# Two-layer compressed interaction network, summed over the embedding dimension

A Trainium2 kernel in raw Bass, and a series of changes to it. Each change is traced through the code, then its result is given.

The kernel splits the 16384 columns of x into 32 chunks of 512 and runs one turn per chunk after a starting turn -1, with layer 0 of a later chunk interleaved with layer 1 of the current one. In `broadcast`, TensorE replicates rows of `x_half` through the 0/1 table `sel` into three PSUM slots of `bc`; VectorE multiplies them by `x_left` or `h`. A product is then contracted directly (NATIVE) or split by ScalarE into `prod_hi` and by VectorE or GPSIMD into `prod_lo`, and `contract` accumulates it with `w`, or with `w_hi` and `w_lo`, into `acc0` or `acc1`. ScalarE applies bias and ReLU, and VectorE reduces groups of 32 columns into `y0` and `y1`. Counting semaphores order the engines: `done` gives the number of pairs finished up to a place, and `last_user` finds the earlier holder of a ring slot.

## The reference

~~~python
import numpy as np
import jax
import jax.numpy as jnp
def _softmax(x, axis=-1):
    return jax.nn.softmax(x, axis=axis)
def _gelu(x):
    return jax.nn.gelu(x, approximate=True)
def _silu(x):
    return jax.nn.silu(x)
def _sigmoid(x):
    return jax.nn.sigmoid(x)
def _layernorm(x, axis=-1, eps=1e-05):
    m = jnp.mean(x, axis=axis, keepdims=True)
    v = jnp.var(x, axis=axis, keepdims=True)
    return (x - m) / jnp.sqrt(v + eps)
def _scatter_add(tgt, idx, src, axis=0):
    return tgt.at[idx].add(src)
def _segment_sum(src, seg, n):
    return jax.ops.segment_sum(src, seg, n)
kernel_name = 'mk_rec_standalone_d1_rec_r8_242de6'
def setup_inputs(seed: int=0):
    np.random.seed(seed)
    _w = jnp.asarray
    def _rec_inputs():
        import jax
        import jax.numpy as jnp
        _rk = jax.random.key(seed)
        r_x = -0.000718957 + 1.00057 * jax.random.normal(jax.random.fold_in(_rk, 1), (512, 40, 32), jnp.float32)
        return r_x
    r_x = _rec_inputs()
    def _L0_rec_setup():
        import jax, jax.numpy as jnp
        import numpy as np
        B, F0, D = (256, 40, 32)
        LAYER0, LAYER1 = (128, 128)
        key = jax.random.key(seed)
        k1, k2, k3 = jax.random.split(key, 3)
        x = jax.random.normal(k1, (B, F0, D), dtype=jnp.float32)
        W0 = jax.random.normal(k2, (F0, F0, LAYER0), dtype=jnp.float32) * 0.05
        b0 = jnp.zeros((LAYER0,), dtype=jnp.float32)
        W1 = jax.random.normal(k3, (F0, LAYER0 // 2, LAYER1), dtype=jnp.float32) * 0.05
        b1 = jnp.zeros((LAYER1,), dtype=jnp.float32)
        return {'x': x, 'W0': W0, 'b0': b0, 'W1': W1, 'b1': b1}
    _L0_rec_all = _L0_rec_setup()
    _L0_rec_in = {k: v for k, v in _L0_rec_all.items() if k in ('W0', 'b0', 'W1', 'b1')}
    del _L0_rec_all
    return {'r_x': r_x, 'L0_rec_W0': _L0_rec_in['W0'], 'L0_rec_b0': _L0_rec_in['b0'], 'L0_rec_W1': _L0_rec_in['W1'], 'L0_rec_b1': _L0_rec_in['b1']}
def reference(r_x, L0_rec_W0, L0_rec_b0, L0_rec_W1, L0_rec_b1):
    import jax
    import jax.numpy as jnp
    def _L0_rec_ref(x, W0, b0, W1, b1):
        import jax, jax.numpy as jnp
        import numpy as np
        B, F0, D = (256, 40, 32)
        LAYER0, LAYER1 = (128, 128)
        h0 = jax.nn.relu(jnp.einsum('bid,bjd,ijs->bsd', x, x, W0) + b0[None, :, None])
        half = LAYER0 // 2
        next_hidden, direct0 = (h0[:, :half, :], h0[:, half:, :])
        direct1 = jax.nn.relu(jnp.einsum('bid,bjd,ijs->bsd', x, next_hidden, W1) + b1[None, :, None])
        result = jnp.concatenate([direct0, direct1], axis=1)
        return jnp.sum(result, axis=-1)
    y = _L0_rec_ref(r_x, L0_rec_W0, L0_rec_b0, L0_rec_W1, L0_rec_b1)
    return y
_drawn_inputs = setup_inputs
def setup_inputs(seed=0):
    import zlib
    import numpy as np
    out = dict(_drawn_inputs(seed))
    spreads = {'L0_rec_b0': (0.0, 0.312), 'L0_rec_b1': (0.0, 0.1)}
    factors = {}
    for name, (base, spread) in spreads.items():
        noise = np.random.default_rng([zlib.crc32(name.encode()), seed]).standard_normal(out[name].shape)
        drawn = base * np.exp(spread * noise) if base else spread * noise
        out[name] = jnp.asarray(drawn.astype(out[name].dtype))
    for name, factor in factors.items():
        out[name] = (out[name] * factor).astype(out[name].dtype)
    return out
~~~

## The kernel

This version passes the check below.

~~~python
from contextlib import ExitStack
import numpy as np
import concourse.bass as bass
from concourse import mybir
B, F, D = 512, 40, 32
S0, S1 = 128, 128
HALF = S0 // 2
N = B * D
NC = 512
CHUNKS = N // NC
BC = NC // D
XR = 2 * F
ROT = 128 // F
K0 = ROT * F
T0 = (F // 2 + 1) // ROT
K1 = 128
T1 = F * HALF // K1
T = T0 + T1
POOL, DVE, NATIVE = "pool", "dve", "native"
LAG = 5
RING = 3
BC_SLOTS, PROD_SLOTS, HI_SLOTS, LO_SLOTS = 3, 6, 14, 7
def _0(i, mode=DVE):
    return (0, tuple(t for t in (2 * i, 2 * i + 1) if t < T0), mode, 2 if i < 2 else 1)
def _1(i, mode=POOL):
    return (1, (2 * i, 2 * i + 1), mode, 0)
FULL = [_0(2), _1(0), _1(1), _0(3), _1(2, DVE), _1(3), _1(4), _1(5), _0(0), _1(6), _1(7), _0(1), _1(8), _1(9)]
PLACES = len(FULL)
START = [_0(i, NATIVE)[:3] + (1,) for i in range(4)] + [_0(0), _0(1)]
PHASES = {
    "first": [None] * (PLACES - len(START)) + START,
    "full": FULL,
    "late": [p if p[3] < 2 else None for p in FULL],
    "last": [p if p[3] < 1 else None for p in FULL],
}
PHASE_OF = {-1: "first", CHUNKS - 2: "late", CHUNKS - 1: "last"}
WAYS = (POOL, DVE, NATIVE)
def phase_of(c):
    return PHASE_OF.get(c, "full") if isinstance(c, int) else "full"
def counted(phase, k, ways):
    return sum(p is not None and p[2] in ways for p in PHASES[phase][:k])
def done(c, k=PLACES, ways=WAYS):
    if isinstance(c, int):
        return sum(counted(phase_of(b), PLACES, ways) for b in range(-1, c)) + counted(phase_of(c), k, ways)
    before = counted("first", PLACES, ways) + counted("full", k, ways)
    return counted("full", PLACES, ways) * c + before
def slot(u, k, slots):
    return ((1 + u) % RING * PLACES + k) % slots
def last_user(c, k, slots, ways):
    while True:
        k -= slots
        if k < 0:
            c, k = c - 1, k + PLACES
        if isinstance(c, int) and c < -1:
            return None
        pair = PHASES[phase_of(c)][k]
        if pair is not None and pair[2] in ways:
            return c, k, pair[2]
def rows_of(layer):
    return K1 if layer else K0
def sel_tables():
    sel = np.zeros((XR, T, 128), np.float32)
    for half in range(2):
        for t in range(T0):
            for p in range(K0):
                sel[2 * ((p // ROT + ROT * t + p % ROT) % F) + half, t, p] = 1
        for t in range(T1):
            for p in range(K1):
                sel[2 * (2 * t + p // HALF) + half, T0 + t, p] = 1
    p = np.arange(128)
    flags = np.stack([p % 2 == 1, p % ROT > 0, p % ROT < ROT - 1], 1).astype(np.float32)
    return sel, flags
def build(nc, xT, w0_ij, w0_ji, w1, sel_dram, columns_dram, yT):
    f32, f32r = mybir.dt.float32, mybir.dt.float32r
    ALU, ACT = mybir.AluOpType, mybir.ActivationFunctionType
    AX = mybir.AxisListType.X
    with ExitStack() as ctx:
        def sb(name, shape, dt=f32):
            return ctx.enter_context(nc.sbuf_tensor(name, shape, dt))
        def ps(name, shape):
            return ctx.enter_context(nc.psum_tensor(name, shape, f32))
        def sem(name):
            return ctx.enter_context(nc.semaphore(name))
        w = sb("w", [128, T, S0])
        w_hi = sb("w_hi", [128, T, S0], f32r)
        w_lo = sb("w_lo", [128, T, S0], f32r)
        sel = sb("sel", [XR, T, 128], f32r)
        columns = sb("columns", [128, 6])
        is_low, rotated, short = (columns[:, i:i + 1] for i in range(3))
        bias0, bias0h, bias1 = (columns[:, i:i + 1] for i in range(3, 6))
        x_rows = sb("x_rows", [XR, RING, NC])
        x_cut = sb("x_cut", [XR, NC], f32r)
        x_half = sb("x_half", [XR, RING, NC], f32r)
        x_left = sb("x_left", [128, RING, NC])
        outputs = sb("outputs", [128, 3, RING, NC])
        h = outputs[:, 0]
        direct0 = outputs[:, 1]
        direct1 = outputs[:, 2]
        prod = sb("prod", [128, PROD_SLOTS, 2, NC])
        prod_hi = sb("prod_hi", [128, HI_SLOTS, 2, NC], f32r)
        prod_lo = sb("prod_lo", [128, LO_SLOTS, 2, NC], f32r)
        y0 = sb("y0", [128, B])
        y1 = sb("y1", [128, B])
        flat = outputs[:].rearrange("p o i n -> p (o i n)")
        sel_in = flat[:XR, :T * 128].rearrange("p (t s) -> p t s", s=128)
        w0_back = flat[:, T * 128:(T + T0) * 128].rearrange("p (t s) -> p t s", s=S0)
        bc = ps("bc", [128, BC_SLOTS, 2, NC])
        acc0 = ps("acc0", [128, NC])
        acc1 = ps("acc1", [128, NC])
        columns_loaded, sel0_loaded, sel1_loaded = sem("columns_loaded"), sem("sel0_loaded"), sem("sel1_loaded")
        w0_loaded, w1_loaded = sem("w0_loaded"), sem("w1_loaded")
        x_rows_loaded = [sem(f"x_rows_loaded{i}") for i in range(RING)]
        x_left_loaded = [sem(f"x_left_loaded{i}") for i in range(RING)]
        sel_ready = sem("sel_ready")
        w0_summed = sem("w0_summed")
        w_hi_ready = sem("w_hi_ready")
        w_lo_ready = sem("w_lo_ready")
        x_cut_ready = sem("x_cut_ready")
        x_half_ready = sem("x_half_ready")
        bc_ready = sem("bc_ready")
        prod_ready = sem("prod_ready")
        hi_ready = sem("hi_ready")
        pool_lo_ready = sem("pool_lo_ready")
        dve_lo_ready = sem("dve_lo_ready")
        pair_done = sem("pair_done")
        h_ready = sem("h_ready")
        direct0_ready = sem("direct0_ready")
        direct1_ready = sem("direct1_ready")
        y_ready = sem("y_ready")
        y_stored = sem("y_stored")
        block = ctx.enter_context(nc.Block())
        def turns(engine, turn):
            turn(-1, -2, 0)
            turn(0, -1, 0)
            loops = (CHUNKS - 3) // RING
            with engine.Fori(0, loops) as it:
                for u in range(RING):
                    turn(it * RING + (1 + u), u, it)
            for c in range(1 + RING * loops, CHUNKS):
                turn(c, (c - 1) % RING, (c - 1) // RING)
        def ring(u, ahead=0):
            return (1 + u + ahead) % RING
        def filling(u, it, ahead):
            return it + ((1 + u + ahead) // RING + 1)
        def has_layer0(c):
            return not isinstance(c, int) or -1 <= c < CHUNKS - 1
        def layer0_end(c):
            return 1 + max(k for k, p in enumerate(PHASES[phase_of(c)])
                           if p is not None and p[0] == 0 and p[3] == 1)
        def at(c, place):
            return PLACES - 1 if isinstance(c, int) and c == -1 else place
        def has_before(c):
            return not isinstance(c, int) or c >= 1
        def makes_x(c):
            return not isinstance(c, int) or -1 <= c < CHUNKS - 3
        def wait_halves_free(engine, c, k, slots):
            user = last_user(c, k, slots, (POOL, DVE))
            if user is not None:
                engine.wait_ge(pair_done, done(user[0], user[1] + 1))
        @block.sync
        def _(sp):
            def load_chunk(c, i):
                x_of = xT[:, bass.ds(c * NC, NC)].unsqueeze(1)
                sp.dma_start(x_rows[:, i, :], x_of.broadcast_to([F, 2, NC])).then_inc(x_rows_loaded[i], 16)
                sp.dma_start(x_left[:K0, i, :], x_of.broadcast_to([F, ROT, NC])).then_inc(x_left_loaded[i], 16)
            sp.dma_start(columns[:], columns_dram).then_inc(columns_loaded, 16)
            load_chunk(0, 0)
            sp.dma_start(sel_in[:, :T0, :], sel_dram[:, :T0, :]).then_inc(sel0_loaded, 16)
            load_chunk(1, 1)
            sp.dma_start(sel_in[:, T0:, :], sel_dram[:, T0:, :]).then_inc(sel1_loaded, 16)
            load_chunk(2, 2)
            def refill(c, i):
                sp.wait_ge(x_half_ready, c - (RING - 1))
                sp.wait_ge(prod_ready, done(c - (RING + 1)))
                load_chunk(c, i)
            loops = (CHUNKS - RING - 1) // RING
            refill(RING, 0)
            with sp.Fori(0, loops) as it:
                for u in range(RING):
                    refill(it * RING + (RING + 1 + u), (1 + u) % RING)
            for c in range(RING + 1 + RING * loops, CHUNKS):
                refill(c, c % RING)
            sp.wait_ge(y_ready, 1)
            sp.dma_start(yT[:HALF, :], y0[HALF:, :]).then_inc(y_stored, 16)
            sp.dma_start(yT[HALF:, :], y1[:]).then_inc(y_stored, 16)
            sp.wait_ge(y_stored, 32)
        @block.gpsimd
        def _(pool):
            def halve(c, i):
                pool.wait_ge(x_cut_ready, c + 1)
                nc.gpsimd.tensor_tensor(x_half[:, i, :], x_rows[:, i, :], x_cut[:].bitcast(f32),
                                        ALU.subtract).then_inc(x_half_ready, 1)
            halve(0, 0)
            pool.wait_ge(w_hi_ready, 1)
            nc.gpsimd.tensor_tensor(w_lo[:K0, :T0, :], w[:K0, :T0, :], w_hi[:K0, :T0, :].bitcast(f32),
                                    ALU.subtract).then_inc(w_lo_ready, 1)
            halve(1, 1)
            pool.wait_ge(w_hi_ready, 2)
            nc.gpsimd.tensor_tensor(w_lo[:, T0:, :], w[:, T0:, :], w_hi[:, T0:, :].bitcast(f32),
                                    ALU.subtract).then_inc(w_lo_ready, 1)
            def turn(c, u, it):
                for k, pair in enumerate(PHASES[phase_of(c)]):
                    if pair is not None and pair[2] == POOL:
                        p, hi, lo = slot(u, k, PROD_SLOTS), slot(u, k, HI_SLOTS), slot(u, k, LO_SLOTS)
                        pool.wait_ge(hi_ready, done(c, k + 1, (POOL, DVE)))
                        wait_halves_free(pool, c, k, LO_SLOTS)
                        nc.gpsimd.tensor_tensor(prod_lo[:, lo], prod[:, p], prod_hi[:, hi].bitcast(f32),
                                                ALU.subtract).then_inc(pool_lo_ready, 1)
                    if k == X_AT and makes_x(c):
                        if has_before(c) or c == 0:
                            pool.wait_ge(bc_ready, done(c))
                        halve(c + 3, ring(u, 3))
            turns(pool, turn)
        @block.scalar
        def _(act):
            act.dma_start(w[:K0, :T0, :], w0_ij).then_inc(w0_loaded, 16)
            act.dma_start(w0_back[:K0], w0_ji).then_inc(w0_loaded, 16)
            act.dma_start(w[:, T0:, :], w1).then_inc(w1_loaded, 16)
            def cut(c, i, times):
                act.wait_ge(x_rows_loaded[i], times * 16)
                if not isinstance(c, int) or c > 0:
                    act.wait_ge(x_half_ready, c)
                nc.scalar.activation(x_cut[:], x_rows[:, i, :], ACT.Copy, scale=is_low[:XR]).then_inc(x_cut_ready, 1)
            act.wait_ge(columns_loaded, 16)
            cut(0, 0, 1)
            act.wait_ge(sel0_loaded, 16)
            nc.scalar.copy(sel[:, :T0, :], sel_in[:, :T0, :]).then_inc(sel_ready, 1)
            act.wait_ge(w0_summed, 1)
            nc.scalar.copy(w_hi[:K0, :T0, :], w[:K0, :T0, :]).then_inc(w_hi_ready, 1)
            cut(1, 1, 1)
            act.wait_ge(sel1_loaded, 16)
            nc.scalar.copy(sel[:, T0:, :], sel_in[:, T0:, :]).then_inc(sel_ready, 1)
            act.wait_ge(w1_loaded, 16)
            nc.scalar.copy(w_hi[:, T0:, :], w[:, T0:, :]).then_inc(w_hi_ready, 1)
            def read_acc0(c, i, pairs):
                act.wait_ge(pair_done, pairs)
                nc.scalar.activation(h[:HALF, i, :], acc0[:HALF, :], ACT.Relu, bias=bias0h[:HALF])
                nc.scalar.activation(h[HALF:, i, :], acc0[:HALF, :], ACT.Relu, bias=bias0h[HALF:]).then_inc(h_ready, 1)
                nc.scalar.activation(direct0[HALF:, i, :], acc0[HALF:, :], ACT.Relu, bias=bias0[HALF:]).then_inc(direct0_ready, 1)
            def read_acc1(c, i):
                act.wait_ge(pair_done, done(c))
                nc.scalar.activation(direct1[:, i, :], acc1[:], ACT.Relu, bias=bias1).then_inc(direct1_ready, 1)
            def turn(c, u, it):
                for k, pair in enumerate(PHASES[phase_of(c)]):
                    if pair is not None and pair[2] != NATIVE:
                        layer, tiles, mode, ahead = pair
                        rows, nt, hi = rows_of(layer), len(tiles), slot(u, k, HI_SLOTS)
                        act.wait_ge(prod_ready, done(c, k + 1))
                        wait_halves_free(act, c, k, HI_SLOTS)
                        of = bc[:rows, slot(u, k, BC_SLOTS), :nt, :] if mode == DVE else prod[:rows, slot(u, k, PROD_SLOTS), :nt, :]
                        nc.scalar.copy(prod_hi[:rows, hi, :nt, :], of).then_inc(hi_ready, 1)
                    if k == ACC1_AT and has_before(c):
                        read_acc1(c - 1, ring(u, -1))
                    if k == at(c, ACC0_AT) and has_layer0(c):
                        read_acc0(c + 1, ring(u, 1), done(c, layer0_end(c)))
                    if k == X_AT and makes_x(c):
                        cut(c + 3, ring(u, 3), filling(u, it, 3))
                if isinstance(c, int) and c == CHUNKS - 1:
                    read_acc1(c, ring(u))
            turns(act, turn)
        @block.vector
        def _(dve):
            dve.wait_ge(w0_loaded, 32)
            dve.wait_ge(columns_loaded, 16)
            for t, flag in ((0, rotated), (T0 - 1, short)):
                nc.vector.scalar_tensor_tensor(w[:K0, t, :], w0_back[:K0, t, :], flag[:K0],
                                               w[:K0, t, :], ALU.mult, ALU.add)
            nc.vector.tensor_tensor(w[:K0, 1:T0 - 1, :], w[:K0, 1:T0 - 1, :], w0_back[:K0, 1:T0 - 1, :],
                                    ALU.add).then_inc(w0_summed, 1)
            dve.wait_ge(w0_summed, 1)
            def reduce0(c, i):
                dve.wait_ge(direct0_ready, c + 1)
                nc.vector.tensor_reduce(y0[HALF:, bass.ds(c * BC, BC)],
                                        direct0[HALF:, i, :].rearrange("p (b d) -> p b d", d=D), AX, ALU.add)
            def reduce1(c, i):
                dve.wait_ge(direct1_ready, c + 1)
                return nc.vector.tensor_reduce(y1[:, bass.ds(c * BC, BC)],
                                               direct1[:, i, :].rearrange("p (b d) -> p b d", d=D), AX, ALU.add)
            def low(c, u, k, layer, tiles):
                rows, nt, hi, lo = rows_of(layer), len(tiles), slot(u, k, HI_SLOTS), slot(u, k, LO_SLOTS)
                dve.wait_ge(hi_ready, done(c, k + 1, (POOL, DVE)))
                wait_halves_free(dve, c, k, LO_SLOTS)
                nc.vector.tensor_tensor(prod_lo[:rows, lo, :nt, :], bc[:rows, slot(u, k, BC_SLOTS), :nt, :],
                                        prod_hi[:rows, hi, :nt, :].bitcast(f32), ALU.subtract).then_inc(dve_lo_ready, 1)
            def turn(c, u, it):
                places = PHASES[phase_of(c)]
                owed = None
                for k, pair in enumerate(places):
                    if pair is not None:
                        layer, tiles, mode, ahead = pair
                        rows, nt, i = rows_of(layer), len(tiles), ring(u, ahead)
                        b, p = slot(u, k, BC_SLOTS), slot(u, k, PROD_SLOTS)
                        dve.wait_ge(bc_ready, done(c, k + 1))
                        if layer == 0 and tiles[0] == 0:
                            dve.wait_ge(x_left_loaded[i], filling(u, it, ahead) * 16)
                        if layer == 1 and tiles[0] == 0:
                            dve.wait_ge(h_ready, c + 1)
                        if mode != DVE:
                            user = last_user(c, k, PROD_SLOTS, (POOL, NATIVE))
                            if user is not None and user[2] == POOL:
                                dve.wait_ge(pool_lo_ready, done(user[0], user[1] + 1, (POOL,)))
                            elif user is not None:
                                dve.wait_ge(pair_done, done(user[0], user[1] + 1))
                        fixed = (h if layer else x_left)[:rows, i, :].unsqueeze(1).broadcast_to([rows, nt, NC])
                        to = bc[:rows, b, :nt, :] if mode == DVE else prod[:rows, p, :nt, :]
                        nc.vector.tensor_tensor(to, bc[:rows, b, :nt, :], fixed, ALU.mult).then_inc(prod_ready, 1)
                    if owed is not None:
                        low(c, u, owed, *places[owed][:2])
                    owed = k if pair is not None and pair[2] == DVE else None
                    if owed is not None and (k + 1 == PLACES or places[k + 1] is None):
                        low(c, u, owed, *places[owed][:2])
                        owed = None
                    if k == at(c, REDUCE0_AT) and has_layer0(c):
                        reduce0(c + 1, ring(u, 1))
                    if k == REDUCE1_AT and has_before(c):
                        reduce1(c - 1, ring(u, -1))
                if isinstance(c, int) and c == CHUNKS - 1:
                    reduce1(c, ring(u)).then_inc(y_ready, 1)
            turns(dve, turn)
        @block.tensor
        def _(pe):
            def broadcast(c, u, k):
                pair = PHASES[phase_of(c)][k]
                if pair is None:
                    return
                layer, tiles, mode, ahead = pair
                i, b = ring(u, ahead), slot(u, k, BC_SLOTS)
                if layer == 0 and tiles[0] == 0:
                    pe.wait_ge(x_half_ready, c + ahead + 1)
                if isinstance(c, int) and c == 0 and layer == 1 and tiles[0] == 0:
                    pe.wait_ge(sel_ready, 2)
                user = last_user(c, k, BC_SLOTS, WAYS)
                if user is not None and user[2] == DVE:
                    pe.wait_ge(dve_lo_ready, done(user[0], user[1] + 1, (DVE,)))
                elif user is not None:
                    pe.wait_ge(prod_ready, done(user[0], user[1] + 1))
                for e, t in enumerate(tiles):
                    last = nc.tensor.matmul(bc[:rows_of(layer), b, e, :], sel[:, layer * T0 + t, :rows_of(layer)],
                                            x_half[:, i, :], start=True, stop=True)
                last.then_inc(bc_ready, 1)
            def contract(c, u, k):
                pair = PHASES[phase_of(c)][k]
                if pair is None:
                    return
                layer, tiles, mode, ahead = pair
                rows, acc = rows_of(layer), acc1 if layer else acc0
                p, hi, lo = slot(u, k, PROD_SLOTS), slot(u, k, HI_SLOTS), slot(u, k, LO_SLOTS)
                first, final = tiles[0] == 0, tiles[-1] == (T1 if layer else T0) - 1
                if first and layer == 0:
                    if isinstance(c, int) and c + ahead == 0:
                        pe.wait_ge(w0_summed, 1)
                    else:
                        pe.wait_ge(direct0_ready, c + ahead)
                    if isinstance(c, int) and c + ahead == 1:
                        pe.wait_ge(w_lo_ready, 1)
                if first and layer == 1:
                    if isinstance(c, int) and c == 0:
                        pe.wait_ge(w_lo_ready, 2)
                    else:
                        pe.wait_ge(direct1_ready, c)
                if mode == NATIVE:
                    pe.wait_ge(prod_ready, done(c, k + 1))
                    for e, t in enumerate(tiles):
                        last = nc.tensor.matmul(acc[:], w[:rows, layer * T0 + t, :], prod[:rows, p, e, :],
                                                start=(first and e == 0), stop=(final and e == len(tiles) - 1))
                else:
                    pe.wait_ge(hi_ready, done(c, k + 1, (POOL, DVE)))
                    for e, t in enumerate(tiles):
                        nc.tensor.matmul(acc[:], w_hi[:rows, layer * T0 + t, :], prod_hi[:rows, hi, e, :],
                                         start=(first and e == 0), stop=False)
                        nc.tensor.matmul(acc[:], w_lo[:rows, layer * T0 + t, :], prod_hi[:rows, hi, e, :],
                                         start=False, stop=False)
                    lo_ready = pool_lo_ready if mode == POOL else dve_lo_ready
                    pe.wait_ge(lo_ready, done(c, k + 1, (mode,)))
                    for e, t in enumerate(tiles):
                        last = nc.tensor.matmul(acc[:], w_hi[:rows, layer * T0 + t, :], prod_lo[:rows, lo, e, :],
                                                start=False, stop=(final and e == len(tiles) - 1))
                last.then_inc(pair_done, 1)
            pe.wait_ge(sel_ready, 1)
            def turn(c, u, it):
                start = PLACES - len(START) if isinstance(c, int) and c == -1 else 0
                for k in range(start, start + LAG if start else 0):
                    broadcast(c, u, k)
                for k in range(start, PLACES):
                    if k + LAG < PLACES:
                        broadcast(c, u, k + LAG)
                    elif not isinstance(c, int) or c < CHUNKS - 1:
                        broadcast(c + 1, u + 1, k + LAG - PLACES)
                    contract(c, u, k)
            turns(pe, turn)
ACC1_AT = 3
ACC0_AT = 8
REDUCE1_AT = 6
REDUCE0_AT = 10
X_AT = 11
def kernel(r_x, L0_rec_W0, L0_rec_b0, L0_rec_W1, L0_rec_b1):
    import concourse.bacc as bacc
    from concourse.bass_utils import run_bass_kernel_spmd
    f32 = mybir.dt.float32
    x, w0, w1 = np.asarray(r_x), np.asarray(L0_rec_W0), np.asarray(L0_rec_W1)
    p, q = np.ogrid[:K0, :T0]
    i = p // ROT + 0 * q
    j = (i + ROT * q + p % ROT) % F
    sel, flags = sel_tables()
    b0, b1 = np.asarray(L0_rec_b0), np.asarray(L0_rec_b1)
    arrays = {
        "x_dram": np.ascontiguousarray(x.transpose(1, 0, 2).reshape(F, N)),
        "w0_ij_dram": np.ascontiguousarray(w0[i, j]),
        "w0_ji_dram": np.ascontiguousarray(w0[j, i]),
        "w1_dram": np.ascontiguousarray(w1.reshape(T1, K1, S1).transpose(1, 0, 2)),
        "sel_dram": sel,
        "columns_dram": np.concatenate([flags, np.stack([b0, np.tile(b0[:HALF], 2), b1], 1)], 1),
    }
    nc = bacc.Bacc("TRN2", target_bir_lowering=False, num_devices=1)
    d = {k: nc.dram_tensor(k, v.shape, f32, kind="ExternalInput").ap() for k, v in arrays.items()}
    y = nc.dram_tensor("y_dram", (S0 - HALF + S1, B), f32, kind="ExternalOutput").ap()
    build(nc, d["x_dram"], d["w0_ij_dram"], d["w0_ji_dram"], d["w1_dram"], d["sel_dram"],
          d["columns_dram"], y)
    r = run_bass_kernel_spmd(nc, [arrays], core_ids=[0])
    return np.ascontiguousarray(r.results[0]["y_dram"].T)
~~~

## The check

Each version is built for the chip and then run in the instruction-level simulator with its race detector on. The run must end, and the outputs must be finite and agree with the reference within bounds. A version can fail by a data race (a PSUM bank conflict among them), a semaphore race, a deadlock, NaN or inf, wrong values, a read of memory that it has not written, or a refusal by the build. The simulator fills memory that was never written with NaN and refuses most reads of bytes that still belong to an earlier tile.

## Change 1, to the kernel above

~~~diff
--- before.py
+++ after.py
@@ -24,7 +24,7 @@
     return (0, tuple(t for t in (2 * i, 2 * i + 1) if t < T0), mode, 2 if i < 2 else 1)
 def _1(i, mode=POOL):
     return (1, (2 * i, 2 * i + 1), mode, 0)
-FULL = [_0(2), _1(0), _1(1), _0(3), _1(2, DVE), _1(3), _1(4), _1(5), _0(0), _1(6), _1(7), _0(1), _1(8), _1(9)]
+FULL = [_0(2), _1(0), _1(1), _0(3), _1(2), _1(3), _1(4), _1(5), _0(0), _1(6), _1(7), _0(1), _1(8), _1(9, NATIVE)]
 PLACES = len(FULL)
 START = [_0(i, NATIVE)[:3] + (1,) for i in range(4)] + [_0(0), _0(1)]
 PHASES = {
@@ -276,12 +276,12 @@
                 dve.wait_ge(direct1_ready, c + 1)
                 return nc.vector.tensor_reduce(y1[:, bass.ds(c * BC, BC)],
                                                direct1[:, i, :].rearrange("p (b d) -> p b d", d=D), AX, ALU.add)
-            def low(c, u, k, layer, tiles):
-                rows, nt, hi, lo = rows_of(layer), len(tiles), slot(u, k, HI_SLOTS), slot(u, k, LO_SLOTS)
+            def low(c, u, k, tiles):
+                nt, hi, lo = len(tiles), slot(u, k, HI_SLOTS), slot(u, k, LO_SLOTS)
                 dve.wait_ge(hi_ready, done(c, k + 1, (POOL, DVE)))
                 wait_halves_free(dve, c, k, LO_SLOTS)
-                nc.vector.tensor_tensor(prod_lo[:rows, lo, :nt, :], bc[:rows, slot(u, k, BC_SLOTS), :nt, :],
-                                        prod_hi[:rows, hi, :nt, :].bitcast(f32), ALU.subtract).then_inc(dve_lo_ready, 1)
+                nc.vector.tensor_tensor(prod_lo[:K0, lo, :nt, :], bc[:K0, slot(u, k, BC_SLOTS), :nt, :],
+                                        prod_hi[:K0, hi, :nt, :].bitcast(f32), ALU.subtract).then_inc(dve_lo_ready, 1)
             def turn(c, u, it):
                 places = PHASES[phase_of(c)]
                 owed = None
@@ -305,10 +305,10 @@
                         to = bc[:rows, b, :nt, :] if mode == DVE else prod[:rows, p, :nt, :]
                         nc.vector.tensor_tensor(to, bc[:rows, b, :nt, :], fixed, ALU.mult).then_inc(prod_ready, 1)
                     if owed is not None:
-                        low(c, u, owed, *places[owed][:2])
+                        low(c, u, owed, places[owed][1])
                     owed = k if pair is not None and pair[2] == DVE else None
                     if owed is not None and (k + 1 == PLACES or places[k + 1] is None):
-                        low(c, u, owed, *places[owed][:2])
+                        low(c, u, owed, places[owed][1])
                         owed = None
                     if k == at(c, REDUCE0_AT) and has_layer0(c):
                         reduce0(c + 1, ring(u, 1))
@@ -347,11 +347,11 @@
                 p, hi, lo = slot(u, k, PROD_SLOTS), slot(u, k, HI_SLOTS), slot(u, k, LO_SLOTS)
                 first, final = tiles[0] == 0, tiles[-1] == (T1 if layer else T0) - 1
                 if first and layer == 0:
-                    if isinstance(c, int) and c + ahead == 0:
+                    if isinstance(c, int) and c == -2:
                         pe.wait_ge(w0_summed, 1)
                     else:
                         pe.wait_ge(direct0_ready, c + ahead)
-                    if isinstance(c, int) and c + ahead == 1:
+                    if isinstance(c, int) and c == -1:
                         pe.wait_ge(w_lo_ready, 1)
                 if first and layer == 1:
                     if isinstance(c, int) and c == 0:
@@ -388,7 +388,7 @@
                         broadcast(c + 1, u + 1, k + LAG - PLACES)
                     contract(c, u, k)
             turns(pe, turn)
-ACC1_AT = 3
+ACC1_AT = 4
 ACC0_AT = 8
 REDUCE1_AT = 6
 REDUCE0_AT = 10
~~~

The change makes `_1(2)` a POOL pair and `_1(9)` a NATIVE one, fixes `low` to `K0` rows, keys two waits in `contract` on `c`, and moves `ACC1_AT` to 4. Two things are to be checked: whether the first NATIVE `contract` reads `w` only after the sum behind `w0_summed`, and whether ACT reaches `read_acc1` without needing a `contract` that waits on `direct1_ready`.

In turn -1 the first layer 0 `contract` is place 8: NATIVE, `ahead` 1. No turn has `c == -2`, so it waits `direct0_ready` 0 and then `pe.wait_ge(w_lo_ready, 1)`. Pool posts that count on a subtract that waits `w_hi_ready` 1; ACT posts `w_hi_ready` after waiting `w0_summed` 1, which rides on the last of three DVE sums. The Trainium skill, page "PSUM — Partial Sum Buffer", calls the VectorE queue strict FIFO. No link waits on PE, so `w` is summed before it is read.

From turn 1 on, `contract(c, 1)` waits `direct1_ready` c, which ACT posts in turn c after its copies at places 0 to 4. The last copy needs `broadcast(c, 4)`, issued at place 13 of turn c-1, and a `prod` slot freed by Pool at (c-1, 12). DVE's own wait on that count, in `reduce1`, stands at place 6. `read_acc1` then asks only for the pairs through turn c-1, all ahead of `contract(c, 1)` on PE. The circle stays open. `low` at `K0` rows fits its only users, the layer 0 pairs.

Verdict: it passes the check.

Result: the version passed the check.

## Change 2, to the kernel above

~~~diff
--- before.py
+++ after.py
@@ -335,8 +335,9 @@
                 elif user is not None:
                     pe.wait_ge(prod_ready, done(user[0], user[1] + 1))
                 for e, t in enumerate(tiles):
-                    last = nc.tensor.matmul(bc[:rows_of(layer), b, e, :], sel[:, layer * T0 + t, :rows_of(layer)],
-                                            x_half[:, i, :], start=True, stop=True)
+                    g = slice(32 * e, 32 * e + 32) if layer else slice(0, XR)
+                    last = nc.tensor.matmul(bc[:rows_of(layer), b, e, :], sel[g, layer * T0 + t, :rows_of(layer)],
+                                            x_half[g, i, :], start=True, stop=True)
                 last.then_inc(bc_ready, 1)
             def contract(c, u, k):
                 pair = PHASES[phase_of(c)][k]
~~~

The change makes each layer 1 broadcast matmul contract over 32 partitions of `sel` and `x_half`, chosen by the tile's position `e` in its pair, instead of all `XR` rows. Two things are to be checked: whether the slices `sel[g]` and `x_half[g]` start at partitions the array can address, and whether every nonzero row of `sel` for tile `t` lies inside `g`.

For layer 1, `g` is partitions 0 to 31 when `e` is 0 and 32 to 63 when `e` is 1, the same for `sel` and `x_half`. The Trainium skill, page "TensorE: Matmul & The Clock Gate", places tiles at 0/32/64/96, and the two outputs lie in different banks of the slot. The addressing holds.

`sel_tables` sets row `2 * (2 * t + p // HALF) + half` for layer 1 tile t, which is rows 4t to 4t+3. Pairs are `(2 * i, 2 * i + 1)`, so even tiles see rows 0 to 31 and odd tiles rows 32 to 63. Tiles 0, 2, 4, 6 (rows up to 27) and 9, 11, 13, 15 (rows 36 to 63) lie inside. Tiles 8, 10, 12, 14, 16, 18 need rows from 32 up; tiles 1, 3, 5, 7 need rows below 32; tiles 17 and 19 need rows 68 to 79.

For those 12 of 20 tiles the sliced `sel` is all zero, and `start=True` writes zeros into `bc`. Their products vanish, so 24 of 40 fields drop out of `acc1`. Output columns 64 to 191 are wrong; layer 0 keeps all `XR` rows.

Verdict: it gives wrong values.

Result: the version gave wrong values.

~~~text
output 0 (512, 192): relative error 3.878e-01 (under 2e-2 is asked for); farthest at (89, 83): 28.722204208374023 for 104.61846923828125
~~~

## Change 3, to the kernel above

~~~diff
--- before.py
+++ after.py
@@ -27,13 +27,16 @@
 FULL = [_0(2), _1(0), _1(1), _0(3), _1(2, DVE), _1(3), _1(4), _1(5), _0(0), _1(6), _1(7), _0(1), _1(8), _1(9)]
 PLACES = len(FULL)
 START = [_0(i, NATIVE)[:3] + (1,) for i in range(4)] + [_0(0), _0(1)]
+SECOND = FULL
+LAST = [_1(0), _1(1), _1(2, DVE), _1(3), _1(4, DVE), _1(5), _1(6, DVE), _1(7), _1(8, DVE), _1(9, NATIVE)]
 PHASES = {
     "first": [None] * (PLACES - len(START)) + START,
+    "second": SECOND,
     "full": FULL,
     "late": [p if p[3] < 2 else None for p in FULL],
-    "last": [p if p[3] < 1 else None for p in FULL],
+    "last": LAST + [None] * (PLACES - len(LAST)),
 }
-PHASE_OF = {-1: "first", CHUNKS - 2: "late", CHUNKS - 1: "last"}
+PHASE_OF = {-1: "first", 0: "second", CHUNKS - 2: "late", CHUNKS - 1: "last"}
 WAYS = (POOL, DVE, NATIVE)
 def phase_of(c):
     return PHASE_OF.get(c, "full") if isinstance(c, int) else "full"
@@ -126,7 +129,7 @@
         h_ready = sem("h_ready")
         direct0_ready = sem("direct0_ready")
         direct1_ready = sem("direct1_ready")
-        y_ready = sem("y_ready")
+        y0_ready, y1_ready = sem("y0_ready"), sem("y1_ready")
         y_stored = sem("y_stored")
         block = ctx.enter_context(nc.Block())
         def turns(engine, turn):
@@ -180,8 +183,9 @@
                     refill(it * RING + (RING + 1 + u), (1 + u) % RING)
             for c in range(RING + 1 + RING * loops, CHUNKS):
                 refill(c, c % RING)
-            sp.wait_ge(y_ready, 1)
+            sp.wait_ge(y0_ready, 1)
             sp.dma_start(yT[:HALF, :], y0[HALF:, :]).then_inc(y_stored, 16)
+            sp.wait_ge(y1_ready, 1)
             sp.dma_start(yT[HALF:, :], y1[:]).then_inc(y_stored, 16)
             sp.wait_ge(y_stored, 32)
         @block.gpsimd
@@ -270,7 +274,7 @@
             dve.wait_ge(w0_summed, 1)
             def reduce0(c, i):
                 dve.wait_ge(direct0_ready, c + 1)
-                nc.vector.tensor_reduce(y0[HALF:, bass.ds(c * BC, BC)],
+                return nc.vector.tensor_reduce(y0[HALF:, bass.ds(c * BC, BC)],
                                         direct0[HALF:, i, :].rearrange("p (b d) -> p b d", d=D), AX, ALU.add)
             def reduce1(c, i):
                 dve.wait_ge(direct1_ready, c + 1)
@@ -310,12 +314,16 @@
                     if owed is not None and (k + 1 == PLACES or places[k + 1] is None):
                         low(c, u, owed, *places[owed][:2])
                         owed = None
-                    if k == at(c, REDUCE0_AT) and has_layer0(c):
-                        reduce0(c + 1, ring(u, 1))
+                    if k == FIRST_REDUCE0_AT and isinstance(c, int) and c == 0:
+                        reduce0(0, 0)
+                    if k == REDUCE0_AT and has_layer0(c) and not (isinstance(c, int) and c == -1):
+                        y0_chunk = reduce0(c + 1, ring(u, 1))
+                        if isinstance(c, int) and c == CHUNKS - 2:
+                            y0_chunk.then_inc(y0_ready, 1)
                     if k == REDUCE1_AT and has_before(c):
                         reduce1(c - 1, ring(u, -1))
                 if isinstance(c, int) and c == CHUNKS - 1:
-                    reduce1(c, ring(u)).then_inc(y_ready, 1)
+                    reduce1(c, ring(u)).then_inc(y1_ready, 1)
             turns(dve, turn)
         @block.tensor
         def _(pe):
@@ -391,7 +399,8 @@
 ACC1_AT = 3
 ACC0_AT = 8
 REDUCE1_AT = 6
-REDUCE0_AT = 10
+REDUCE0_AT = 12
+FIRST_REDUCE0_AT = 2
 X_AT = 11
 def kernel(r_x, L0_rec_W0, L0_rec_b0, L0_rec_W1, L0_rec_b1):
     import concourse.bacc as bacc
~~~

The change gives the last chunk a dense order `LAST` with its own modes, names a "second" phase equal to `FULL`, moves the `reduce0` calls, and splits `y_ready` into `y0_ready` and `y1_ready`. Two things are to be checked: whether slot reuse and the `direct1_ready` wait under `LAST` stay ordered without a cycle, and whether `y0_ready` follows every write of `y0[HALF:]`.

`LAST` fills places 0 to 9 of turn 31. PE issues `broadcast(31, 0)` to `(31, 4)` during turn 30, and `contract(31, 0)` waits `direct1_ready` 31. ACT posts that at place 3, after copies 0 to 3 and `pair_done` 438, which is 6 + 30·14 + 12, all earlier contracts. `broadcast(31, 5)`, issued just before, reuses place 2's `bc` slot and waits for its `low`; that needs copies 0 to 2 and the `prod_lo` slot of (30, 9). Places 7 and 9 wait for `low` of 4 and 6, whose `prod_lo` slots come from (30, 4) and (30, 13). Pool's subtract at 7 and `low` at 8 reuse the slots of places 0 and 1, contracted earlier. No wait points forward.

`reduce0` writes `y0[HALF:]` for chunk 0 at place 2 of turn 0, then for chunks 1 to 31 at place 12 of turns 0 to 30: 32 groups of 16 columns. `y0_ready` rides on the one in turn 30, the last of them on DVE's strict FIFO queue. `y1_ready` rides on the final `reduce1`. Each store follows its writes.

Verdict: it passes the check.

Result: the version passed the check.

## Change 4, on top of change 1

~~~diff
--- before.py
+++ after.py
@@ -347,11 +347,11 @@
                 p, hi, lo = slot(u, k, PROD_SLOTS), slot(u, k, HI_SLOTS), slot(u, k, LO_SLOTS)
                 first, final = tiles[0] == 0, tiles[-1] == (T1 if layer else T0) - 1
                 if first and layer == 0:
-                    if isinstance(c, int) and c == -2:
+                    if isinstance(c, int) and c + ahead == 0:
                         pe.wait_ge(w0_summed, 1)
                     else:
                         pe.wait_ge(direct0_ready, c + ahead)
-                    if isinstance(c, int) and c == -1:
+                    if isinstance(c, int) and c + ahead == 1:
                         pe.wait_ge(w_lo_ready, 1)
                 if first and layer == 1:
                     if isinstance(c, int) and c == 0:
~~~

The change makes `contract` choose its layer 0 startup waits by `c + ahead`, the chunk being accumulated, instead of by the turn `c`. Two things are to be checked: whether the first NATIVE read of `w` comes after the sum that `w0_summed` signals, and whether every layer 0 read of `w_hi` and `w_lo` comes after the `w_lo_ready` wait.

The layer 0 pairs with mode NATIVE are places 8 to 11 of turn -1, with `ahead` 1, so `c + ahead` is 0. Place 8 holds tile 0 and takes `pe.wait_ge(w0_summed, 1)`. DVE posts that on the third of its sums, which cover tiles 0, 6 and 1 to 5 on a strict FIFO queue and wait only for `w0_loaded` and `columns_loaded`. Places 9 to 11 follow in PE program order, so all seven tiles of `w` are summed before they are read.

Place 12 is `_0(0)` with `ahead` 2, so `c + ahead` is 1 and it waits `direct0_ready` 1 and `w_lo_ready` 1. It is the first layer 0 pair in DVE mode, hence the first to read `w_hi` or `w_lo` of tiles 0 to 6. Pool's first `w_lo` subtract posts the count after waiting `w_hi_ready` 1, so one wait covers both tables, and later pairs follow on PE.

`direct0_ready` 1 needs `pair_done` 4, which is places 8 to 11, and ACT's copies for 12 and 13, whose broadcasts precede `contract` at 8. Nothing circles.

Verdict: it passes the check.

Result: the version passed the check.

## Change 5, on top of change 1

~~~diff
--- before.py
+++ after.py
@@ -18,6 +18,7 @@
 T = T0 + T1
 POOL, DVE, NATIVE = "pool", "dve", "native"
 LAG = 5
+START_LAG = 3
 RING = 3
 BC_SLOTS, PROD_SLOTS, HI_SLOTS, LO_SLOTS = 3, 6, 14, 7
 def _0(i, mode=DVE):
@@ -26,14 +27,16 @@
     return (1, (2 * i, 2 * i + 1), mode, 0)
 FULL = [_0(2), _1(0), _1(1), _0(3), _1(2), _1(3), _1(4), _1(5), _0(0), _1(6), _1(7), _0(1), _1(8), _1(9, NATIVE)]
 PLACES = len(FULL)
-START = [_0(i, NATIVE)[:3] + (1,) for i in range(4)] + [_0(0), _0(1)]
+def only(ahead, modes={}):
+    return [p[:2] + (modes.get(p[3], p[2]), p[3]) if p[3] in ahead else None for p in FULL]
 PHASES = {
-    "first": [None] * (PLACES - len(START)) + START,
+    "pre": only((2,), {2: NATIVE}),
+    "first": only((1, 2), {1: NATIVE}),
     "full": FULL,
-    "late": [p if p[3] < 2 else None for p in FULL],
-    "last": [p if p[3] < 1 else None for p in FULL],
+    "late": only((0, 1)),
+    "last": only((0,)),
 }
-PHASE_OF = {-1: "first", CHUNKS - 2: "late", CHUNKS - 1: "last"}
+PHASE_OF = {-2: "pre", -1: "first", CHUNKS - 2: "late", CHUNKS - 1: "last"}
 WAYS = (POOL, DVE, NATIVE)
 def phase_of(c):
     return PHASE_OF.get(c, "full") if isinstance(c, int) else "full"
@@ -41,8 +44,8 @@
     return sum(p is not None and p[2] in ways for p in PHASES[phase][:k])
 def done(c, k=PLACES, ways=WAYS):
     if isinstance(c, int):
-        return sum(counted(phase_of(b), PLACES, ways) for b in range(-1, c)) + counted(phase_of(c), k, ways)
-    before = counted("first", PLACES, ways) + counted("full", k, ways)
+        return sum(counted(phase_of(b), PLACES, ways) for b in range(-2, c)) + counted(phase_of(c), k, ways)
+    before = counted("pre", PLACES, ways) + counted("first", PLACES, ways) + counted("full", k, ways)
     return counted("full", PLACES, ways) * c + before
 def slot(u, k, slots):
     return ((1 + u) % RING * PLACES + k) % slots
@@ -51,7 +54,7 @@
         k -= slots
         if k < 0:
             c, k = c - 1, k + PLACES
-        if isinstance(c, int) and c < -1:
+        if isinstance(c, int) and c < -2:
             return None
         pair = PHASES[phase_of(c)][k]
         if pair is not None and pair[2] in ways:
@@ -92,16 +95,15 @@
         x_cut = sb("x_cut", [XR, NC], f32r)
         x_half = sb("x_half", [XR, RING, NC], f32r)
         x_left = sb("x_left", [128, RING, NC])
-        outputs = sb("outputs", [128, 3, RING, NC])
-        h = outputs[:, 0]
-        direct0 = outputs[:, 1]
-        direct1 = outputs[:, 2]
+        h = sb("h", [128, RING, NC])
+        direct0 = sb("direct0", [128, RING, NC])
+        direct1 = sb("direct1", [128, RING, NC])
         prod = sb("prod", [128, PROD_SLOTS, 2, NC])
         prod_hi = sb("prod_hi", [128, HI_SLOTS, 2, NC], f32r)
         prod_lo = sb("prod_lo", [128, LO_SLOTS, 2, NC], f32r)
         y0 = sb("y0", [128, B])
         y1 = sb("y1", [128, B])
-        flat = outputs[:].rearrange("p o i n -> p (o i n)")
+        flat = prod[:].rearrange("p s e n -> p (s e n)")
         sel_in = flat[:XR, :T * 128].rearrange("p (t s) -> p t s", s=128)
         w0_back = flat[:, T * 128:(T + T0) * 128].rearrange("p (t s) -> p t s", s=S0)
         bc = ps("bc", [128, BC_SLOTS, 2, NC])
@@ -130,6 +132,7 @@
         y_stored = sem("y_stored")
         block = ctx.enter_context(nc.Block())
         def turns(engine, turn):
+            turn(-2, -3, 0)
             turn(-1, -2, 0)
             turn(0, -1, 0)
             loops = (CHUNKS - 3) // RING
@@ -304,13 +307,12 @@
                         fixed = (h if layer else x_left)[:rows, i, :].unsqueeze(1).broadcast_to([rows, nt, NC])
                         to = bc[:rows, b, :nt, :] if mode == DVE else prod[:rows, p, :nt, :]
                         nc.vector.tensor_tensor(to, bc[:rows, b, :nt, :], fixed, ALU.mult).then_inc(prod_ready, 1)
-                    if owed is not None:
-                        low(c, u, owed, places[owed][1])
-                    owed = k if pair is not None and pair[2] == DVE else None
-                    if owed is not None and (k + 1 == PLACES or places[k + 1] is None):
+                        if mode == DVE:
+                            owed = k
+                    if owed is not None and (owed < k or k + 1 == PLACES or places[k + 1] is None):
                         low(c, u, owed, places[owed][1])
                         owed = None
-                    if k == at(c, REDUCE0_AT) and has_layer0(c):
+                    if k == REDUCE0_AT and has_layer0(c):
                         reduce0(c + 1, ring(u, 1))
                     if k == REDUCE1_AT and has_before(c):
                         reduce1(c - 1, ring(u, -1))
@@ -378,16 +380,28 @@
                 last.then_inc(pair_done, 1)
             pe.wait_ge(sel_ready, 1)
             def turn(c, u, it):
-                start = PLACES - len(START) if isinstance(c, int) and c == -1 else 0
-                for k in range(start, start + LAG if start else 0):
-                    broadcast(c, u, k)
-                for k in range(start, PLACES):
+                if isinstance(c, int) and c == -2:
+                    start()
+                    return
+                if isinstance(c, int) and c == -1:
+                    return
+                for k in range(PLACES):
                     if k + LAG < PLACES:
                         broadcast(c, u, k + LAG)
                     elif not isinstance(c, int) or c < CHUNKS - 1:
                         broadcast(c + 1, u + 1, k + LAG - PLACES)
                     contract(c, u, k)
+            def start():
+                here = [(c, c - 1, k) for c in (-2, -1) for k in range(PLACES) if PHASES[phase_of(c)][k]]
+                ahead = here + [(0, -1, k) for k in range(LAG)]
+                for n in range(len(here)):
+                    for at in ahead[:START_LAG + 1] if n == 0 else ahead[START_LAG + n:START_LAG + n + 1]:
+                        broadcast(*at)
+                    contract(*here[n])
+                for at in ahead[START_LAG + len(here):]:
+                    broadcast(*at)
             turns(pe, turn)
+LAYER0_END = 1 + next(k for k, p in enumerate(FULL) if p[0] == 0 and p[1][-1] == T0 - 1)
 ACC1_AT = 4
 ACC0_AT = 8
 REDUCE1_AT = 6
~~~

The change adds a "pre" phase and turn -2 with matching bounds in `done` and `last_user`, gives the tensor engine a `start` function, and moves `sel_in` and `w0_back` from `outputs` onto `prod`. Two things are to be checked: whether `start` and the `read_acc0` at `at(c, ACC0_AT)` wait without a cycle, and whether `prod` is written only after the staged data beneath is consumed.

`at` still puts `read_acc0` for chunk 0 at place 13 of turn -1, behind ACT's copy for place 11, which waits `prod_ready` 6. DVE makes that sixth product after `reduce0(0)` at place 10, which waits `direct0_ready` 1, posted only by that `read_acc0`. Turn -1 therefore holds a closed circle between ACT and DVE.

On `prod`, `sel_in` takes columns 0 to 3455 and `w0_back` 3456 to 4351. The product of (-2, 8) goes to slot 4, columns 4096 to 5119, over `w0_back` alone, which DVE finished under its own `dve.wait_ge(w0_summed, 1)`.

The product of (-2, 11) goes to slot 25 % 6 = 1, columns 1024 to 2047, inside `sel_in[:, T0:, :]` at 896 to 3455. ACT reads those columns in its second `sel` copy, the one that brings `sel_ready` to 2. The product waits `bc_ready` 2, PE behind it has waited for `sel_ready` only up to 1, and `last_user` finds no earlier holder. Nothing orders DVE's write after ACT's read. This write belongs to turn -2, so it is met before DVE arrives at the circle.

Verdict: it fails with a data race.

Result: the version failed with a data race.

~~~text
RaceCondition: Single-core race (core 0)
WRITE(prod) without proper synchronization with prior op READ(prod) which is Activation instruction #8, but this WRITE is only synchronized with Activation instructions through #5.
Prior Instruction I-535 : ACT TensorCopy wait:S[sel1_loaded]>=16 out=[dt.float32r@sel_set+896:[[3456, 80], [1, 2560]]] in=[dt.float32@prod_set+896:[[6144, 80], [1, 2560]]]  update:S[sel_ready]++1
Current Instruction I-1050 : DVE TensorTensor wait:S[bc_ready]>=2 out=[dt.float32@prod_set+1024:[[6144, 120], [1, 1024]]] in=[dt.float32@bc_set+1024:[[3072, 120], [1, 1024]], dt.float32@x_left_set:[[1536, 120], [0, 2], [1, 512]]] op=AluOpType.mult  update:S[prod_ready]++1
~~~
